# A change to a kernel

A Trainium2 kernel in raw Bass. Each change is traced through the code before it is run; then its result is given, and at the end why.

## The inputs

From the reference program:

~~~python
kernel_name = 'mk_lm_tower_d1_tok_ids1024_r4_4f51e9'
~~~

The reference program's inputs, by name, type and shape:

~~~text
x: int32 [8, 256]
L0_tok_level_emb: float32 [32, 256]
L0_attn_Wq: float32 [256, 256]
L0_attn_bq: float32 [256]
L0_attn_Wk: float32 [256, 256]
L0_attn_bk: float32 [256]
L0_attn_Wv: float32 [256, 256]
L0_attn_bv: float32 [256]
L0_attn_Wo: float32 [256, 256]
L0_attn_bo: float32 [256]
L0_attn_Er: float32 [512, 16]
L0_ffn_norm1_w: float32 [256]
L0_ffn_norm2_w: float32 [256]
L0_ffn_wq: float32 [256, 256]
L0_ffn_wk: float32 [256, 256]
L0_ffn_wv: float32 [256, 256]
L0_ffn_wo: float32 [256, 256]
L0_ffn_router_w: float32 [256, 8]
L0_ffn_sh_gate: float32 [256, 512]
L0_ffn_sh_up: float32 [256, 512]
L0_ffn_sh_down: float32 [512, 256]
L0_ffn_e_gate: float32 [8, 256, 512]
L0_ffn_e_up: float32 [8, 256, 512]
L0_ffn_e_down: float32 [8, 512, 256]
~~~

## The kernel

This version passes the check below. Parts that the changes do not touch are left out, as marked.

~~~python
import concourse.bass as bass
from concourse import mybir
from contextlib import ExitStack
F32 = mybir.dt.float32
F32R = mybir.dt.float32r
BF16 = mybir.dt.bfloat16
I32 = mybir.dt.int32
U32 = mybir.dt.uint32
ALU = mybir.AluOpType
ACT = mybir.ActivationFunctionType
AX = mybir.AxisListType
B, S, D = 8, 256, 256
T = B * S
H, DK = 16, 16
L = 32
E, F = 8, 512
P = 128
NT = T // P
DC = D // P
FC = F // P
QK_SCALE = 1.0 / DK ** 0.5
EMB_SCALE = 0.15
LN_EPS, RMS_EPS = 1e-5, 1e-6
LEFT = (0, 0, 1, 0, 2, 1)
RIGHT = (0, 1, 0, 2, 0, 1)
SLOTS = len(LEFT)
KP = SLOTS * DK
L3 = 3 * L
BP = 2
NPAIR = B // BP
QI = 16
# ... lines 32 to 37 stand in the diff
class Shared:
    pass
def names(n):
    return [str(i) for i in range(n)]
def first(i):
    return isinstance(i, int) and i == 0
class Chain:
    def __init__(self, eng, sem):
        self.eng, self.sem, self.base, self.k, self.trip, self.per = eng, sem, 0, 0, None, 0
    def enter(self, trip, per):
        self.base, self.k, self.trip, self.per = self.base + self.k, 0, trip, per
    def leave(self, trips):
        assert self.k == self.per, self.k
        self.base, self.k, self.trip = self.base + trips * self.per, 0, None
    def __call__(self, ins, apart=None):
        ins.then_inc(self.sem, 1)
        self.k += 1
        done = self.base + self.k
        self.eng.wait_ge(self.sem, done if self.trip is None else self.trip * self.per + done)
        if apart is not None:
            self.eng.sem_inc(apart)
def build_program(nc, a, outs):
    ctx = ExitStack()
    with ctx:
        def sem(name):
            return ctx.enter_context(nc.semaphore(name))
        def kept(name, shape, dt):
            return ctx.enter_context(nc.sbuf_tensor(name, shape, dt))
        g = Shared()
        g.sem = sem
        g.ps = ctx.enter_context(nc.psum_tensor("ps", [P, 8, 512], F32))
        g.identF = kept("identF", [P, P], F32)
        g.identB = kept("identB", [P, P], BF16)
# ... lines 71 to 77 stand in the diff
        g.XS = kept("XS", [P, NT, D], F32)
        g.pick = kept("pick", [P, 2, NT, E], F32)
        g.share = kept("share", [P, NT, 2], F32)
        g.LG = kept("LG", [P, NT, E], F32)
# ... lines 82 to 90 stand in the diff
                    return low.enter_context(nc.sbuf_tensor(name, shape, dt))
                g.WoT = lo("WoT", [P, DC, D], F32)
                g.R3 = lo("R3", [L3, D], BF16)
                g.OH3 = lo("OH3", [L3, (NPAIR + 1) * BP * S], BF16)
                g.ErT = lo("ErT", [KP, 2 * S], BF16)
                g.QT = lo("QT", [L, H, KP], BF16)
                g.ACP = lo("ACP", [L, H, L3], BF16)
# ... lines 98 to 104 left out
def split(eng, do, src, rest, rest2, out):
    do(eng.tensor_copy(out[0], src))
    do(eng.tensor_tensor(rest, src, out[0], ALU.subtract))
    do(eng.tensor_copy(out[1], rest))
    do(eng.tensor_tensor(rest2, rest, out[1], ALU.subtract))
    do(eng.tensor_copy(out[2], rest2))
def tables(nc, g, a):
    sem, ps = g.sem, g.ps
    s_in = [sem("in_" + n) for n in ("tok", "tab", "w", "er", "id", "wo", "bias")]
    s_dve, s_act, s_pool = sem("tab_dve"), sem("tab_act"), sem("tab_pool")
    s_lv, s_lvp, s_ln, s_xt, s_xtc, s_proj, s_sp, s_qkT, s_qkTc, s_ac, s_er, s_erT, s_idb, s_rs, s_zero = (
        sem("tab_" + n) for n in "levels levelsB norm xT xTc proj split qkT qkTc ac er erT idb rstd zero".split())
    with ExitStack() as c:
        def sb(n, sh, dt):
            return c.enter_context(nc.sbuf_tensor("t_" + n, sh, dt))
        tok, tokf = sb("tok", [B, S], I32), sb("tokf", [B, S], F32)
        acc, Dl, nD, rD, zer, lev = (sb(n, [B, S], F32) for n in ("acc", "Dl", "nD", "rD", "zer", "lev"))
        sel, lvl = sb("sel", [B, B, L3], F32), sb("lvl", [L3, 1], F32)
# ... lines 123 to 132 stand in the diff
        er, e1, e2 = sb("er", [P, 4, DK], F32), sb("e1", [P, 4, DK], F32), sb("e2", [P, 4, DK], F32)
# ... lines 134 to 140 stand in the diff
            @block.sync
            def _(sp):
                sp.dma_start(emb[:], a["emb"]).then_inc(s_in[1], 16)
                sp.dma_start(g.identF[:], a["ident"]).then_inc(s_in[4], 16)
                sp.dma_start(tok[:], a["x"]).then_inc(s_in[0], 16)
                sp.dma_start(sel[:], a["sel"]).then_inc(s_in[0], 16)
                sp.dma_start(lvl[:], a["lvl"]).then_inc(s_in[0], 16)
# ... lines 148 to 150 left out
                sp.dma_start(g.xs.rearrange("(n p r) d -> p n (r d)", r=3, p=P), zfill.unsqueeze(1).to_broadcast([P, SLOTS_X // 3, 3 * D])
# ... lines 152 to 154 left out
            def _(act):
                for n, w in enumerate((a["WqT"], a["WkT"], a["WvT"])):
                    act.dma_start(W[:, n], w).then_inc(s_in[2], 16)
                act.dma_start(bias[:], a["bias"]).then_inc(s_in[6], 16)
                act.dma_start(bo[:], a["bo"]).then_inc(s_in[6], 16)
                copy = lambda out, in_: nc.scalar.activation(out, in_, ACT.Copy)
                act.wait_ge(s_xt, 1)
                copy(xT[:], psf[:, 2048:2048 + DC * L].rearrange("p (c l) -> p c l", c=DC)).then_inc(s_xtc, 1)
                act.wait_ge(s_qkT, 1)
                for n in range(2):
                    copy(qkT[:, n].rearrange("p h l -> p (h l)"), ps[0:KP, 5 + n].bitcast(BF16)[:, 0:512]).then_inc(s_qkTc, 1)
                act.wait_ge(s_erT, 1)
                copy(g.ErT[:], ps[0:KP, 4].bitcast(BF16)[:, 0:512]).then_inc(s_act, 1)
# ... lines 168 to 188 left out
            def _(dve):
# ... lines 190 to 198 left out
                V.tensor_copy(g.identB[:], g.identF[:]).then_inc(s_idb, 1)
                V.tensor_scalar(g.negIB[:], g.identF[:], -1.0, None, ALU.mult).then_inc(s_idb, 1)
# ... lines 201 to 221 left out
                for n in range(SLOTS):
                    at = slice(n * DK, (n + 1) * DK)
# ... lines 224 to 236 left out
            def _(pe):
                mm = nc.tensor.matmul
# ... lines 239 to 268 left out
def level_attention(nc, g):
    sem, ps = g.sem, g.ps
    (s_evac, s_mx, s_tr, s_m, s_qp, s_qb, s_ap, s_ab, s_vp, s_vs, s_pv, s_ot, s_ms, s_apart) = (
        sem("la_" + n) for n in ("evac halfmax turned max q_made q_kept a_made a_kept "
                                 "v_made v_kept pv out init apart").split())
    s_built, s_ready, s_exp = ([sem("la_" + n + k) for k in names(2)] for n in ("built", "ready", "exp"))
    NS = 2 * STEPS
    UN = H // 2
    FIRST = ((6, 7), (2, 3))
    with ExitStack() as c:
        def sb(n, sh, dt):
            return c.enter_context(nc.sbuf_tensor("la_" + n, sh, dt))
        def flat(x, pattern):
            return x[:].rearrange(pattern)
        QB = flat(g.V2, "p t h d -> p (t h d)").bitcast(BF16)[0:KP].rearrange("p (f b h i) -> p f b h i", f=2, b=BP, h=H)
        AQ = flat(g.XS, "p t d -> p (t d)").bitcast(BF16)[0:L3].rearrange("p (f b h i) -> p f b h i", f=2, b=BP, h=H)
        rows = flat(g.HS, "p t d -> p (t d)")
        VW = BP * 2 * H * PADV
# ... lines 287 to 293 stand in the diff
            @block.gpsimd
            def _(pool):
                nc.gpsimd.memset(Vs[:, :, :, :, DK:PADV], 0.0).then_inc(s_ms, 1)
                pool.wait_ge(s_ms, 1)
                nc.gpsimd.memset(Vs[:, :, :, :, DK:DK + 1], 1.0).then_inc(s_ms, 1)
            @block.tensor
            def _(pe):
                mm = nc.tensor.matmul
                def make_unit(pair, half, u, made, banks=(6, 7), kept=None):
# ... lines 303 to 305 left out
                    rhs = OHq[:, bass.ds(pair, 1), :, half, :]
                    for k in range(2):
                        last = mm(ps[0:KP, banks[0], k * BP * P:(k + 1) * BP * P], g.QT[:, 2 * u + k], rhs, start=True, stop=True)
# ... lines 309 to 314 left out
                def build(pair, n, jh):
                    half, k = divmod(n % NS, STEPS)
                    q0 = k * QI
                    if n >= 2:
                        pe.wait_ge(s_exp[jh], pair * NS + n - 1)
                    bank = ps[:, 2 * (n % 2) + jh]
# ... lines 321 to 325 left out
                    for i in range(QI):
                        w0 = S - (half * P + q0 + i) + jh * P
                        last = mm(cols[:, :, i], g.ErT[:, w0:w0 + P], q[:, :, q0 + i], start=False, stop=False,
                                  skip_group_check=True)
                    last.then_inc(s_built[jh], 1)
# ... lines 331 to 335 left out
                def subtract_max(pair, n):
                    pe.wait_ge(s_m, pair * NS + n + 1)
                    for jh in range(2):
# ... lines 339 to 341 left out
                        last.then_inc(s_ready[jh], 1)
                def make_values(pair, b):
                    pe.wait_ge(s_vs, pair * BP + b + 1)
                    pe.wait_ge(s_ot, pair * 4 + 1)
# ... lines 346 to 349 left out
                def weigh_values(pair, half, b, groups):
                    if groups[0] == 0:
                        for jh in range(2):
                            pe.wait_ge(s_exp[jh], pair * NS + (half + 1) * STEPS)
                        pe.wait_ge(s_vs, pair * BP + BP + 1)
                        pe.wait_ge(s_ot, pair * 4 + half * 2 + b + 1)
# ... lines 356 to 361 left out
                    if groups[-1] == NG - 1:
                        last.then_inc(s_pv, 1)
# ... lines 364 to 393 left out
            def _(act):
                def keep_unit(half, u, made, bank=7):
                    act.wait_ge(s_ap, made)
                    nc.scalar.activation(AQ[:, half, :, 2 * u:2 * u + 2], ps[0:L3, bank].rearrange("p (h b i) -> p b h i", h=2, b=BP),
                                         ACT.Copy).then_inc(s_ab, 1)
                def copy_half(pair, n):
                    act.wait_ge(s_built[0], pair * NS + n + 1)
                    nc.scalar.activation(SA[:, n % 2], ps[:, 2 * (n % 2)], ACT.Copy).then_inc(s_evac, 1)
                nc.scalar.activation(AQ[0:1, 0, 0, 0, 0:1], g.identF[0:1, 0:1], ACT.Copy).then_inc(s_ab, 1)
                nc.scalar.activation(Vs[0:1, 0, 0, 0, 0:1], g.identF[0:1, 0:1], ACT.Copy).then_inc(s_vs, 1)
                act.wait_ge(s_vs, 1)
# ... lines 405 to 408 left out
                with act.Fori(0, NPAIR) as pair:
                    for n in range(NS):
# ... lines 411 to 414 left out
                        if n < BP:
                            act.wait_ge(s_vp, pair * BP + n + 1)
                            nc.scalar.activation(Vs[:, n, :, :, 0:DK], ps[:, 5].rearrange("p (j h d) -> p j h d", j=2, h=H),
                                                 ACT.Copy).then_inc(s_vs, 1)
                        for jh in range(2):
                            act.wait_ge(s_ready[jh], pair * NS + n + 1)
                            nc.scalar.activation(PT[:, half, jh, :, k * QI:(k + 1) * QI],
                                                 ps[:, 2 * (n % 2) + jh].rearrange("p (h i) -> p h i", i=QI),
                                                 ACT.Exp, scale=QK_SCALE).then_inc(s_exp[jh], 1)
# ... lines 424 to 426 left out
            def _(dve):
# ... lines 428 to 431 left out
                def keep_out(pair, half, b):
                    dve.wait_ge(s_pv, pair * 4 + half * 2 + b + 1)
                    nc.vector.tensor_copy(g.OT[:, bass.ds(pair * 4 + b * 2 + half, 1)], ps[:, 5].rearrange("p (o g i) -> p o g i", o=1, g=NG)
                                          ).then_inc(s_ot, 1)
                nc.vector.memset(QB[0:1, 0, 0, 0, 0:1], 0.0).then_inc(s_qb, 1)
                nc.vector.memset(g.OT[0:1, 0, 0, 0:1], 0.0).then_inc(s_ot, 1)
                dve.wait_ge(s_qb, 1)
                dve.wait_ge(s_ot, 1)
# ... lines 440 to 446 left out
                with dve.Fori(0, NPAIR) as pair:
                    for n in range(NS):
                        half, k = divmod(n, STEPS)
                        dve.wait_ge(s_tr, pair * NS + n + 1)
                        nc.vector.reduce_max(m[:, n % 2], XT.rearrange("p (q j) -> p q j", q=4), AX.X).then_inc(s_m, 1)
# ... lines 452 to 460 left out
GT = 2
GN = NT // GT
GC = GT * P
def pe_turn_rows(nc, pe, g, s, i):
    pe.wait_ge(s.ots, i + 1)
    if not first(i):
        pe.wait_ge(s.at, i)
    for k in range(GT):
        for grp in range(NG):
            last = nc.tensor.transpose(g.ps[:, k, grp * P:(grp + 1) * P], s.OTs[:, k, grp], g.identF[:])
    last.then_inc(s.rows, 1)
def pe_turn_att(nc, pe, g, s, i):
    pe.wait_ge(s.at, i + 1)
# ... lines 474 to 479 left out
def act_keep_att(nc, act, g, s, i, s_h):
# ... lines 481 to 483 left out
    nc.scalar.activation(s.ATT[:], g.ps[:, 2].rearrange("p (c t) -> p c t", c=DC), ACT.Copy).then_inc(s.attc, 1)
def dve_fetch_sums(nc, dve, g, s, i):
    nc.vector.tensor_copy(s.OTs[:], g.OT[:, bass.ds(i * GT, GT)]).then_inc(s.ots, 1)
def dve_divide_heads(nc, dve, g, s, i):
    dve.wait_ge(s.rows, i + 1)
    if not first(i):
        dve.wait_ge(s.at, i)
    rows = g.ps[:, 0:GT].rearrange("p k (h d) -> p (k h) d", d=PADV)
    nc.vector.reciprocal(s.rec[:], rows[:, :, DK]).then_inc(s.recip, 1)
# ... lines 493 to 495 left out
    nc.vector.tensor_tensor(s.AT[:].rearrange("p k (h d) -> p (k h) d", d=DK), rows[:, :, 0:DK],
                            s.rec[:].unsqueeze(2).to_broadcast([P, GT * H, DK]), ALU.mult).then_inc(s.at, 1)
def head_buffers(g, c, nc, tag):
    def sb(n, sh):
        return c.enter_context(nc.sbuf_tensor(tag + n, sh, F32))
    s = Shared()
    s.OTs, s.AT, s.ATT, s.rec = sb("OTs", [P, GT, NG, P]), sb("AT", [P, GT, D]), sb("ATT", [P, DC, GC]), sb("rec", [P, GT * H])
    s.ots, s.rows, s.recip, s.at, s.att, s.attc = (g.sem(tag + n) for n in ("ots", "rows", "recip", "at", "att", "attc"))
    return s
def project(nc, g, a):
    sem, ps = g.sem, g.ps
    (s_h, s_hs, s_var, s_rs, s_x, s_ms, s_r2, s_hn, s_ht, s_htc, s_moved, s_v, s_vk, s_dv, s_half, s_apart) = (
        sem("pj_" + n) for n in "h hs var rs x ms r2 hn ht htc moved v vkept dve half apart".split())
    s_q, s_hi, s_r1, s_mi, s_lo = ([sem("pj_" + n + k) for k in "qk"] for n in ("made_", "high_", "rest_", "mid_", "low_"))
    with ExitStack() as c:
        def sb(n, sh, dt):
            return c.enter_context(nc.sbuf_tensor("pj_" + n, sh, dt))
        s = head_buffers(g, c, nc, "pj_")
        st, mv, half = sb("st", [P, GT, 6], F32), sb("mv", [P, GT, 8], F32), sb("half", [P, GT], F32)
        hn, hT = sb("hn", [P, GT, D], F32), sb("hT", [P, DC, GC], F32)
        w1 = sb("w1", [P, D], F32)
# ... lines 517 to 523 stand in the diff
                sp.dma_start(w1[:], a["w1"]).then_inc(s_moved, 16)
                for n, w in enumerate((a["wq"], a["wk"], a["wv"])):
                    sp.dma_start(W[:, n], w).then_inc(s_moved, 16)
# ... lines 527 to 539 stand in the diff
            def _(pool):
                nc.gpsimd.memset(half[:], -0.5).then_inc(s_half, 1)
                pool.wait_ge(s_half, 1)
                def powers(t):
                    pool.wait_ge(s_var, t + 1)
                    nc.gpsimd.tensor_tensor(mv[:, :, 3], mv[:, :, 2], half[:], ALU.pow).then_inc(s_rs, 1)
                    pool.wait_ge(s_ms, t + 1)
                    nc.gpsimd.tensor_tensor(mv[:, :, 5], mv[:, :, 4], half[:], ALU.pow).then_inc(s_r2, 1)
                def low(i, n):
                    pool.wait_ge(s_mi[n], i + 1)
                    nc.gpsimd.tensor_tensor(parts[:, n, 2], r1[:, n], parts[:, n, 1], ALU.subtract).then_inc(s_lo[n], 1)
                powers(0)
                with pool.Fori(0, GN - 1) as t:
# ... lines 553 to 555 left out
                for n in range(2):
                    low(GN - 1, n)
            @block.tensor
            def _(pe):
                mm = nc.tensor.matmul
# ... lines 561 to 594 left out
                pe.wait_ge(s_moved, 64)
# ... lines 596 to 613 left out
            def _(act):
                def copy(out, in_):
                    return nc.scalar.activation(out, in_, ACT.Copy)
                def residual(i):
                    act.wait_ge(s_h, i + 1)
                    copy(g.HS[:, bass.ds(i * GT, GT)], ps[:, 3].rearrange("p (k d) -> p k d", d=D)).then_inc(s_hs, 1)
                def turned(i):
                    act.wait_ge(s_ht, i + 1)
                    copy(hT[:], ps[:, 4].rearrange("p (c t) -> p c t", c=DC)).then_inc(s_htc, 1)
                def high(i, n):
                    act.wait_ge(s_q[n], i + 1)
                    act.wait_ge(s_moved, i * 32 + 64)
                    copy(parts[:, n, 0], ps[:, 5 + n]).then_inc(s_hi[n], 1)
                def mid(i, n):
                    act.wait_ge(s_r1[n], i + 2)
                    copy(parts[:, n, 1], r1[:, n]).then_inc(s_mi[n], 1)
                def value(i):
                    act.wait_ge(s_v, i + 1)
                    copy(g.V2[:, bass.ds(i * GT, GT)], ps[:, 7].rearrange("p (k h d) -> p k h d", h=H, d=DK)).then_inc(s_vk, 1)
# ... lines 633 to 657 left out
            def _(dve):
                V = nc.vector
                do = Chain(dve, s_dv)
                def rest(i, n):
                    dve.wait_ge(s_hi[n], i + 1)
                    V.tensor_tensor(r1[:, n], ps[:, 5 + n], parts[:, n, 0], ALU.subtract).then_inc(s_r1[n], 1)
# ... lines 664 to 685 left out
                for n in range(2):
                    V.memset(parts[0:1, n, 0, 0:1], 0.0).then_inc(s_r1[n], 1)
# ... lines 688 to 694 left out
                dve.wait_ge(s_moved, 64)
# ... lines 696 to 705 left out
                    rest(t, 1)
                with dve.Fori(0, GN - 3) as t:
                    do.enter(t, 2 + 2 * GT)
                    trip(t, True, True)
                do.leave(GN - 3)
                trip(GN - 3, True, False)
# ... lines 712 to 844 stand in the diff
        sem("rt_" + n) for n in "in h x2 var r2 hn ht htc h2 logits lkept dve half kept apart".split())
    with ExitStack() as c:
        def sb(n, sh, dt):
            return c.enter_context(nc.sbuf_tensor("rt_" + n, sh, dt))
        s = head_buffers(g, c, nc, "rt_")
        st, mv, half = sb("st", [P, GT, 6], F32), sb("mv", [P, GT, 6], F32), sb("half", [P, GT], F32)
        X2, hn, hT = sb("X2", [P, GT, D], F32), sb("hn", [P, GT, D], F32), sb("hT", [P, DC, GC], F32)
        w2, W, rw = sb("w2", [P, D], F32), sb("W", [P, DC, D], F32), sb("rw", [P, DC, E], F32)
        with nc.Block() as block:
            @block.sync
            def _(sp):
                for o, i in ((W, a["wo"]), (w2, a["w2"]), (rw, a["rw"])):
# ... lines 857 to 861 left out
            def _(pool):
                nc.gpsimd.memset(half[:], -0.5).then_inc(s_half, 1)
                pool.wait_ge(s_half, 1)
                with pool.Fori(0, GN) as t:
# ... lines 866 to 868 left out
                    nc.gpsimd.tensor_copy(g.XS[:, bass.ds(t * GT, GT)], hn[:]).then_inc(s_kept, 1)
            @block.tensor
            def _(pe):
                mm = nc.tensor.matmul
# ... lines 873 to 886 left out
                def logits(i):
# ... lines 888 to 892 left out
                    last.then_inc(s_lg, 1)
# ... lines 894 to 913 left out
            def _(act):
                def turned(i):
                    act.wait_ge(s_ht, i + 1)
                    nc.scalar.activation(hT[:], ps[:, 4].rearrange("p (c t) -> p c t", c=DC), ACT.Copy).then_inc(s_htc, 1)
                    act.wait_ge(s_htc, i + 1)
                    nc.scalar.activation(g.H2T[:, :, bass.ds(i * GC, GC)], hT[:], ACT.Copy).then_inc(s_h2, 1)
# ... lines 920 to 928 left out
            def _(dve):
                V = nc.vector
                do = Chain(dve, s_dv)
                def moments(i):
# ... lines 933 to 935 left out
                    V.tensor_tensor(X2[:], ps[:, 3].rearrange("p (k d) -> p k d", d=D), g.XS[:, bass.ds(i * GT, GT)], ALU.add).then_inc(s_x2, 1)
# ... lines 937 to 951 left out
                def keep_logits(i):
                    dve.wait_ge(s_lg, i + 1)
                    V.tensor_copy(g.LG[:, bass.ds(i * GT, GT)], ps[:, 5, 0:GT * E].rearrange("p (k e) -> p k e", e=E)).then_inc(s_lgk, 1)
# ... lines 955 to 971 left out
                with dve.Fori(0, GN - 3) as t:
                    do.enter(t, 3 + 2 * GT)
                    trip(t, True, True)
                do.leave(GN - 3)
                trip(GN - 3, True, False)
                trip(GN - 2, False, False)
                keep_logits(GN - 1)
def experts(nc, g, a, outs):
    sem, ps = g.sem, g.ps
    (s_hid, s_sil, s_act_, s_y, s_acc, s_out, s_c, s_m, s_cnt, s_dv, s_pos, s_sc) = (
        sem("ex_" + n) for n in "hidden silu act y acc out consts member count dve places scattered".split())
# ... lines 983 to 989 stand in the diff
    s_o = [sem("out" + n) for n in names(2)]
    NS = SLOTS_X
    with ExitStack() as c:
        def sb(n, sh, dt):
            return c.enter_context(nc.sbuf_tensor("ex_" + n, sh, dt))
        WG, WU, WD = sb("WG", [P, E, DC, F], F32), sb("WU", [P, E, DC, F], F32), sb("WD", [P, E, FC, D], F32)
        SG, SU, SD = g.SG, g.SU, g.SD
        sil, hidS = sb("sil", [P, 2, 512], F32), sb("hidS", [P, FC, 512], F32)
        v8, ix, es = sb("v8", [P, NT, E], F32), sb("ix", [P, NT, E], U32), sb("es", [P, NT, E], F32)
        fx, p, ed, iota = sb("fx", [P, NT, 2], F32), sb("p", [P, NT, 4], F32), sb("ed", [P, NT], F32), sb("iota", [P, E], F32)
        before, ones, place, tile_no = sb("before", [P, P], F32), sb("ones", [P, P], BF16), sb("place", [P, E, NT], F32), sb("tile_no", [1, NS, E], F32)
        befB, mem = sb("befB", [P, P], BF16), sb("mem", [P, E, NT], BF16)
        tot, run, cnt, base = sb("tot", [P, E, NT], F32), sb("run", [P, E, NT], F32), sb("cnt", [P, E], F32), sb("base", [P, E], F32)
        zer, tl, incl, cmp_ = sb("zer", [P, E * NT], F32), sb("tl", [P, E], F32), sb("incl", [P, E], F32), sb("cmp", [P, E, NT], F32)
        pos, pp, pf, pidx = sb("pos", [P, E, NT], F32), sb("pp", [P, NT, E], F32), sb("pf", [P, 2, NT], F32), sb("pidx", [P, 2, NT], U32)
        ce, ef, eid = sb("ce", [1, NS, E], F32), sb("ef", [1, NS], F32), sb("eid", [1, NS], I32)
# ... lines 1006 to 1008 left out
        G = hidS[:].rearrange("p r (n d) -> p r n d", n=2)
        ov = outs.rearrange("(t p) d -> t p d", p=P)
        with nc.Block() as block:
            @block.sync
            def _(sp):
                for o, i in ((before, "before"), (place, "place"), (tile_no, "tile_no"), (iota, "iota")):
# ... lines 1015 to 1021 stand in the diff
                def load_slot(s, n):
                    sp.wait_ge(s_xT, s - 1)
                    sp.dma_start(XR[:, n], g.xs[bass.ds(s * P, P)]).then_inc(s_x[n], 16)
                def store_slot(s, n):
                    sp.wait_ge(s_yk, s + 2)
                    sp.dma_start(g.ys[bass.ds(s * P, P)], Y[:, n]).then_inc(s_yst[n], 16)
                load_slot(2, 0)
                with sp.Fori(0, NS // 2 - 1) as t:
# ... lines 1030 to 1038 left out
            def _(pool):
                pool.wait_ge(s_pos, 1)
                for t in range(NT):
                    for n in range(2):
                        nc.gpsimd.indirect_dma_start(out=g.xs, out_offset=bass.IndirectOffsetOnAxis(ap=pidx[:, n, t:t + 1], axis=0),
                                                     in_=g.XS[:, t], in_offset=None).then_inc(s_sc, 16)
                for n in range(2):
                    pool.wait_ge(s_yst[n], (NS - n + 1) // 2 * 16 + 16)
                for t in range(NT):
                    if t >= RING:
                        pool.wait_ge(s_fin, 2 * (t - RING + 1))
                    for n in range(2):
                        nc.gpsimd.indirect_dma_start(out=G[:, t % RING, n], out_offset=None, in_=g.ys,
                                                     in_offset=bass.IndirectOffsetOnAxis(ap=pidx[:, n, t:t + 1], axis=0)).then_inc(s_ga[t % RING], 16)
            @block.tensor
            def _(pe):
                mm = nc.tensor.matmul
# ... lines 1056 to 1064 left out
                def down(tg):
# ... lines 1066 to 1068 left out
                    for k in range(4):
                        for f in range(FC):
                            last = mm(ps[:, 4 + k // 2, (k % 2) * D:(k % 2 + 1) * D], hidS[:, f, k * P:(k + 1) * P], SD[:, f], start=f == 0, stop=f == 3)
# ... lines 1072 to 1074 left out
                for tg in range(4):
                    if tg < 3:
                        up(tg + 1, (0,))
                    down(tg)
                    if tg == 0:
                        pe.wait_ge(s_m, 2)
                        memf = mem[:].rearrange("p e t -> p (e t)")
                        mm(ps[:, 7, 0:P], befB[:], memf, start=True, stop=True)
                        mm(ps[:, 7, P:2 * P], ones[:], memf, start=True, stop=True).then_inc(s_cnt, 1)
# ... lines 1084 to 1091 stand in the diff
                    pe.wait_ge(s_x[x_done[0]], x_done[1])
                    if x_done[2]:
                        pe.wait_ge(s_xTc, s)
                    for cc in range(DC):
                        last = nc.tensor.transpose(ps[:, 6, cc * P:(cc + 1) * P], XR[:, x_done[0], cc * P:(cc + 1) * P], g.identF[:])
                    last.then_inc(s_xT, 1)
                def gate_up(s, n, e):
                    pe.wait_ge(s_xTc, s + 1)
                    for w, bk, s_done in ((flatG, 0, s_g), (flatU, 2, s_u)):
                        for cc in range(DC):
                            last = mm(ps[:, bk + n], xT[:, n, cc], w[:, bass.ds(e + cc * F, F)], start=cc == 0, stop=cc == 1)
# ... lines 1103 to 1132 left out
            def _(act):
                A = nc.scalar.activation
                for n in range(4 * FC):
                    if n == FC:
                        act.wait_ge(s_d, 1)
                        A(es[:], es[:], ACT.Exp).then_inc(s_e, 1)
                        act.wait_ge(s_dd, 1)
                        A(ed[:], ed[:], ACT.Exp).then_inc(s_ee, 1)
# ... lines 1141 to 1143 left out
                    A(sil[:, n % 2], ps[:, 2 * (n % 2)], ACT.Silu).then_inc(s_sil, 1)
                def rows_gate(s, n):
                    act.wait_ge(s_xT, s + 1)
                    A(xT[:, n], ps[:, 6, 0:D].rearrange("p (c i) -> p c i", c=DC), ACT.Copy).then_inc(s_xTc, 1)
                    act.wait_ge(s_g, s + 1)
                    A(sl[:, n], ps[:, n], ACT.Silu).then_inc(s_si, 1)
# ... lines 1150 to 1157 left out
            def _(dve):
# ... lines 1159 to 1173 left out
                def picks():
                    V.tensor_tensor(es[:], v8[:], v8[:, :, 0:1].to_broadcast([P, NT, E]), ALU.subtract).then_inc(s_d, 1)
# ... lines 1176 to 1259 left out
def kernel(**inputs):
# ... lines 1261 to 1263 left out
    def given(name):
        return np.asarray(inputs[name])
    def rows(w):
        return np.ascontiguousarray(w.reshape(DC, P, -1).transpose(1, 0, 2))
    sel = np.zeros((B, B, L3), np.float32)
    sel[np.arange(B), np.arange(B)] = 1
    arrays = dict(
        before=np.triu(np.ones((P, P), np.float32), 1),
        place=np.ascontiguousarray(np.broadcast_to(P * np.arange(NT, dtype=np.float32), (P, E, NT))),
        tile_no=np.repeat(np.arange(SLOTS_X, dtype=np.float32), E).reshape(1, SLOTS_X, E),
        x=given("x"), sel=sel, lvl=(np.arange(L3) % L).astype(np.float32)[:, None].copy(),
        iota=np.ascontiguousarray(np.broadcast_to(np.arange(E, dtype=np.float32), (P, E))),
        er=np.ascontiguousarray(given("L0_attn_Er")[::-1].reshape(4, P, DK).transpose(1, 0, 2)), emb=given("L0_tok_level_emb"),
        ident=np.eye(P, dtype=np.float32), bo=np.ascontiguousarray(np.broadcast_to(given("L0_attn_bo"), (L, D))),
        bias=np.ascontiguousarray(np.broadcast_to(np.stack([given("L0_attn_b" + k) for k in "qkv"]), (L, 3, D))),
# ... lines 1279 to 1285 stand in the diff
    aps = {n: nc.dram_tensor("in_" + n, v.shape, mybir.dt.from_np(v.dtype), kind="ExternalInput").ap() for n, v in arrays.items()}
    out = nc.dram_tensor("out", [T, D], F32, kind="ExternalOutput").ap()
    build_program(nc, aps, out)
    r = run_bass_kernel_spmd(nc, [{"in_" + n: v for n, v in arrays.items()}], core_ids=[0])
    return r.results[0]["out"].reshape(B, S, D)
~~~

## The check

Each version is built for the chip and then run in the instruction-level simulator with its race detector on. The run must end, and the outputs must be finite and agree with the reference within bounds. A version can fail by a data race, a semaphore race, a deadlock, NaN or inf, wrong values, a read of memory that it has not written, or a refusal by the build. The simulator fills memory that was never written with NaN and refuses most reads of bytes that still belong to an earlier tile.

## Change 1, to the kernel above

~~~diff
--- before.py
+++ after.py
@@ -32,6 +32,9 @@
 STEPS = P // QI
 COLS = BP * H * QI
 PADV = 32
+RB = 3
+ARENA = 4 * H * S
+QK_WORDS = RB * H * S
 SLOTS_X = (2 * T + E * (P - 1)) // P
 RING = 4
 NG = H // 4
@@ -71,7 +74,7 @@
         g.negIB = kept("negIB", [P, P], BF16)
         g.xs = nc.dram_tensor("expert_in", [SLOTS_X * P, D], F32, kind="Internal").ap()
         g.ys = nc.dram_tensor("expert_out", [SLOTS_X * P, D], F32, kind="Internal").ap()
-        g.qd = nc.dram_tensor("qk_parts", [2, 3, D, T], BF16, kind="Internal").ap()
+        g.qd = nc.dram_tensor("qk_parts", [2, B, 3, D, S], BF16, kind="Internal").ap()
         g.HS = kept("HS", [P, NT, D], F32)
         g.V2 = kept("V2", [P, NT, H, DK], F32)
         g.H2T = g.V2[:].rearrange("p t h d -> p (t h d)").rearrange("p (c t) -> p c t", c=DC)
@@ -82,9 +85,10 @@
         g.SG, g.SU = kept("SG", [P, DC, F], F32), kept("SU", [P, DC, F], F32)
         g.SD = kept("SD", [P, FC, D], F32)
         g.s_sw, g.s_zd = sem("shared_w"), sem("zeroed")
-        g.s_ld = [sem("fa_load" + n) for n in names(2)]
+        g.s_ld = [sem("fa_load" + n) for n in names(RB)]
         with ExitStack() as mid:
-            g.QK = mid.enter_context(nc.sbuf_tensor("QK", [KP, 2, 2, H, S], BF16))
+            g.A = mid.enter_context(nc.sbuf_tensor("arena", [P, ARENA], F32))
+            g.QK = g.A[0:KP + 1, 0:QK_WORDS].bitcast(BF16).rearrange("p (r k h t) -> p r k h t", r=RB, k=2, h=H)
             g.OT = mid.enter_context(nc.sbuf_tensor("OT", [P, NT, NG, P], F32))
             with ExitStack() as low:
                 def lo(name, shape, dt):
@@ -123,10 +127,9 @@
         emb, xt, bo = sb("emb", [L, D], F32), sb("xt", [L, D], F32), sb("bo", [L, D], F32)
         st, mv, half = sb("st", [L, 6], F32), sb("mv", [L, 4], F32), sb("half", [L, 1], F32)
         xT = sb("xT", [P, DC, L], F32)
-        W = sb("W", [P, 3, DC, D], F32)
+        W = g.A[:, 0:3 * DC * D].rearrange("p (n c d) -> p n c d", n=3, c=DC)
         zfill = g.SG[:].rearrange("p c f -> p (c f)")[:, 0:3 * D]
-        bias, tab = sb("bias", [L, 3, D], F32), sb("tab", [L, 3, D], F32)
-        r1, r2 = sb("r1", [L, 3, D], F32), sb("r2", [L, 3, D], F32)
+        bias, tab, r1, r2 = (g.A[0:L, (6 + 3 * k) * D:(9 + 3 * k) * D].rearrange("p (n d) -> p n d", n=3) for k in range(4))
         parts = [sb("part" + i, [L, 3, D], BF16) for i in names(3)]
         KT = sb("KT", [L, H, KP], BF16)
         qkT = sb("qkT", [KP, 2, H, L], BF16)
@@ -134,7 +137,7 @@
         eparts = [sb("epart" + i, [P, 4, DK], BF16) for i in names(3)]
         EP = sb("EP", [P, 4, SLOTS, DK], BF16)
         ac, a1, a2 = sb("ac", [L, H, L], F32), sb("a1", [L, H, L], F32), sb("a2", [L, H, L], F32)
-        rr, rr1, rr2 = sb("rr", [L, D], F32), sb("rr1", [L, D], F32), sb("rr2", [L, D], F32)
+        rr, rr1, rr2 = (g.A[0:L, (18 + k) * D:(19 + k) * D] for k in range(3))
         rparts = sb("rparts", [L, 3, D], BF16)
         psf = ps[:].rearrange("p a b -> p (a b)")
         with nc.Block() as block:
@@ -287,7 +290,7 @@
         Vs = rows[:, 0:VW].rearrange("p (b j h d) -> p b j h d", b=BP, j=2, h=H)
         SA, SM = (rows[:, VW + k * COLS:VW + (k + 1) * COLS].bitcast(BF16).rearrange("p (n c) -> p n c", n=2) for k in range(2))
         m = sb("m", [P, 2, 4], BF16)
-        PT = sb("PT", [P, 2, 2, BP * H, P], F32)
+        PT = g.A[:].rearrange("p (f j h i) -> p f j h i", f=2, j=2, h=BP * H)
         OHq = g.OH3[0:L].rearrange("p (q b f i) -> p q b f i", b=BP, f=2, i=P)
         XT = ps[:, 4].bitcast(BF16)[:, 0:512]
         with nc.Block() as block:
@@ -517,7 +520,7 @@
         W = sb("W", [P, 3, DC, D], F32)
         r1 = sb("r1", [P, 2, DC * GC], F32)
         parts = sb("parts", [P, 2, 3, DC * GC], BF16)
-        qd = g.qd.rearrange("k a (m p) t -> k p (a m) t", p=P)
+        qd = g.qd.rearrange("k b a (m p) t -> k p b (a m) t", p=P)
         with nc.Block() as block:
             @block.sync
             def _(sp):
@@ -527,13 +530,19 @@
                 def store(t):
                     for k in range(2):
                         sp.wait_ge(s_lo[k], t + 1)
-                        sp.dma_start(qd[k, :, :, bass.ds(t * GC, GC)], parts[:, k].rearrange("p a (m t) -> p (a m) t", m=DC)).then_inc(s_moved, 16)
+                        sp.dma_start(qd[k, :, bass.ds(t, 1)], parts[:, k].rearrange("p a (m t) -> p (a m) t", m=DC).unsqueeze(1)).then_inc(s_moved, 16)
                 for t in range(2):
                     store(t)
-                sp.wait_ge(s_moved, 64 + 2 * 32)
-                for b in range(2):
-                    load_packed(g, sp, b, b)
-                with sp.Fori(2, GN) as t:
+                for b in range(RB):
+                    sp.wait_ge(s_moved, 64 + (b + 2) * 32)
+                    if b == 0:
+                        load_packed(g, sp, 0, 0)
+                        store(2)
+                    elif b == 1:
+                        load_packed(g, sp, 1, 1)
+                        store(3)
+                load_packed(g, sp, 2, 2)
+                with sp.Fori(4, GN) as t:
                     store(t)
                 sp.wait_ge(s_moved, 64 + GN * 32)
             @block.gpsimd
@@ -712,133 +721,136 @@
                 trip(GN - 2, False, False)
                 for n in range(2):
                     rest(GN - 1, n)
-def load_packed(g, sp, b, par):
-    src = g.qd.rearrange("k a (h d) t -> k a d h t", d=DK)
+def load_packed(g, sp, b, ring):
     for k, side in enumerate((LEFT, RIGHT)):
         for n in range(SLOTS):
-            sp.dma_start(g.QK[n * DK:(n + 1) * DK, par, k], src[k, side[n], :, :, bass.ds(b * S, S)]).then_inc(g.s_ld[par], 16)
+            sp.dma_start(g.QK[n * DK:(n + 1) * DK, ring, k], g.qd[k, b, side[n]].rearrange("(d h) t -> d h t", h=H)).then_inc(g.s_ld[ring], 16)
 def full_attention(nc, g):
     sem, ps = g.sem, g.ps
-    (s_sc, s_max, s_lg, s_exp, s_pv, s_ot, s_vs, s_pad) = (sem("fa_" + n) for n in "scores max less exp pv out values pad".split())
+    (s_sc, s_max, s_mt, s_mtc, s_row, s_lg, s_exp, s_pv, s_ot, s_vs, s_pad) = (
+        sem("fa_" + n) for n in "scores max turned minus row less exp pv out values pad".split())
     s_ld, QK = g.s_ld, g.QK
     HP = H // 2
+    PAIRS = B * HP
+    HALF = HP // 2
+    LEAD = HP
+    LOADED = 2 * SLOTS * 16
     with ExitStack() as c:
         def sb(n, sh, dt):
             return c.enter_context(nc.sbuf_tensor("fa_" + n, sh, dt))
         m = sb("m", [P, 2, H, 2], BF16)
-        PT = sb("PT", [P, 2, 4, 2, S], F32)
+        MT = sb("MT", [H, 2, P], BF16)
+        PT = g.A[:, QK_WORDS:].rearrange("p (r k j i) -> p r k j i", r=2, k=4, j=2)
         Vs = sb("Vs", [P, 2, 2, H, PADV], F32)
+        MX = ps[0:H, 7].bitcast(BF16)[:, 0:P]
         with nc.Block() as block:
             @block.sync
             def _(sp):
-                with sp.Fori(0, B // 2 - 1) as t:
-                    for par in range(2):
-                        sp.wait_ge(s_lg, (2 * t + par + 1) * HP)
-                        load_packed(g, sp, 2 * t + 2 + par, par)
+                for b in range(RB, B):
+                    sp.wait_ge(s_lg, (b - RB + 1) * HP)
+                    load_packed(g, sp, b, b % RB)
             @block.tensor
             def _(pe):
                 mm = nc.tensor.matmul
-                def scores(b, par, h):
-                    if h >= 2:
-                        pe.wait_ge(s_max, b * H + h - 1)
-                    for half in range(2):
-                        last = mm(ps[:, h % 2, half * S:(half + 1) * S], QK[:, par, 0, h, half * P:(half + 1) * P], QK[:, par, 1, h],
-                                  start=True, stop=True)
-                    last.then_inc(s_sc, 1)
-                def less_max(b, par, hp):
-                    if hp >= 2:
-                        pe.wait_ge(s_exp, b * HP + hp - 1)
-                    pe.wait_ge(s_max, b * H + 2 * hp + 2)
+                def scores(x):
+                    b, hp = divmod(x, HP)
+                    if hp == 0:
+                        pe.wait_ge(s_ld[b % RB], (b // RB + 1) * LOADED)
+                    for h in (2 * hp, 2 * hp + 1):
+                        if b * H + h >= 2:
+                            pe.wait_ge(s_max, b * H + h - 1)
+                        for half in range(2):
+                            last = mm(ps[:, h % 2, half * S:(half + 1) * S], QK[0:KP, b % RB, 0, h, half * P:(half + 1) * P], QK[0:KP, b % RB, 1, h],
+                                      start=True, stop=True)
+                        last.then_inc(s_sc, 1)
+                def turn_max(q):
+                    b, hh = divmod(q, 2)
+                    pe.wait_ge(s_max, (q + 1) * H // 2)
+                    nc.tensor.transpose(MX, m[:, b % 2, hh * H // 2:(hh + 1) * H // 2].rearrange("p h f -> p (h f)"), g.identB[:]).then_inc(s_mt, 1)
+                def less_max(x):
+                    b, hp = divmod(x, HP)
+                    q = x // HALF
+                    if x % HALF == 0:
+                        pe.wait_ge(s_row, (q + 1) * 16)
+                    if x >= 2:
+                        pe.wait_ge(s_exp, x - 1)
                     for k in range(2):
                         h = 2 * hp + k
-                        bank = ps[:, 2 + 2 * (hp % 2) + k]
                         for jh in range(2):
-                            mm(bank[:, jh * S:(jh + 1) * S], QK[:, par, 1, h, jh * P:(jh + 1) * P], QK[:, par, 0, h],
-                               start=jh == 0, stop=False, skip_group_check=True)
-                        for jh in range(2):
-                            for half in range(2):
-                                at = jh * S + half * P
-                                last = mm(bank[:, at:at + P], m[:, par, h, half:half + 1].to_broadcast([P, P]), g.negIB[:],
-                                          start=False, stop=True, skip_group_check=True)
+                            last = mm(ps[:, 2 + 2 * (x % 2) + k, jh * S:(jh + 1) * S], QK[:, b % RB, 1, h, jh * P:(jh + 1) * P], QK[:, b % RB, 0, h],
+                                      start=True, stop=True)
                     last.then_inc(s_lg, 1)
-                def weigh(b, par, grp):
-                    pe.wait_ge(s_exp, b * HP + 2 * grp + 2)
-                    if grp % 2 == 0:
-                        pe.wait_ge(s_ot, b * 2 + grp // 2 + 1)
+                def weigh(y):
+                    b, grp = divmod(y, NG)
+                    if grp == 0:
+                        pe.wait_ge(s_vs, b + 1)
+                    pe.wait_ge(s_exp, 2 * y + 2)
+                    if y % 2 == 0 and y:
+                        pe.wait_ge(s_ot, y // 2)
                     for jh in range(2):
                         for k in range(4):
-                            last = mm(ps[32 * k:32 * k + PADV, 6 + grp // 2, (grp % 2) * S:(grp % 2 + 1) * S],
-                                      Vs[:, par, jh, 4 * grp + k], PT[:, grp % 2, k, jh], start=jh == 0, stop=jh == 1, skip_group_check=True)
+                            last = mm(ps[32 * k:32 * k + PADV, 6, (y % 2) * S:(y % 2 + 1) * S],
+                                      Vs[:, b % 2, jh, 4 * grp + k], PT[:, y % 2, k, jh], start=jh == 0, stop=jh == 1, skip_group_check=True)
                     last.then_inc(s_pv, 1)
-                def begin(b, par, loaded):
-                    pe.wait_ge(s_ld[par], loaded)
-                    for h in range(2):
-                        scores(b, par, h)
-                LOADED = 2 * SLOTS * 16
-                def sequence(t, par, more):
-                    b = 2 * t + par
-                    for h in (2, 3):
-                        scores(b, par, h)
-                    pe.wait_ge(s_vs, b + 1)
-                    for hp in range(HP):
-                        less_max(b, par, hp)
-                        for h in (2 * hp + 4, 2 * hp + 5):
-                            if h < H:
-                                scores(b, par, h)
-                        if hp % 2 == 0 and hp:
-                            weigh(b, par, hp // 2 - 1)
-                    if more:
-                        begin(b + 1, 1 - par, (t + 1 + par) * LOADED)
-                    weigh(b, par, NG - 1)
-                begin(0, 0, LOADED)
-                pe.wait_ge(s_pad, 2)
-                with pe.Fori(0, B // 2 - 1) as t:
-                    for par in range(2):
-                        sequence(t, par, True)
-                sequence(B // 2 - 1, 0, True)
-                sequence(B // 2 - 1, 1, False)
+                for x in range(LEAD):
+                    scores(x)
+                    if x == HALF:
+                        turn_max(0)
+                pe.wait_ge(s_pad, 3)
+                for x in range(PAIRS):
+                    less_max(x)
+                    if x + LEAD < PAIRS:
+                        scores(x + LEAD)
+                    if x % HALF == 0 and x // HALF + 1 < 2 * B:
+                        turn_max(x // HALF + 1)
+                    if x % 2 == 0 and x:
+                        weigh(x // 2 - 1)
+                weigh(PAIRS // 2 - 1)
             @block.gpsimd
             def _(pool):
+                nc.gpsimd.memset(QK[KP:KP + 1, :, 1].rearrange("p r h t -> p r (h t)"), 1.0).then_inc(s_pad, 1)
                 nc.gpsimd.memset(Vs[:, :, :, :, DK:PADV], 0.0).then_inc(s_pad, 1)
-                pool.wait_ge(s_pad, 1)
+                pool.wait_ge(s_pad, 2)
                 nc.gpsimd.memset(Vs[:, :, :, :, DK:DK + 1], 1.0).then_inc(s_pad, 1)
+                for b in range(B):
+                    if b >= 2:
+                        pool.wait_ge(s_pv, (b - 1) * NG)
+                    nc.gpsimd.tensor_copy(Vs[:, b % 2, :, :, 0:DK], g.V2[:, 2 * b:2 * b + 2]).then_inc(s_vs, 1)
             @block.scalar
             def _(act):
-                with act.Fori(0, B // 2) as t:
-                    for par in range(2):
-                        b = 2 * t + par
-                        nc.scalar.activation(Vs[:, par, :, :, 0:DK], g.V2[:, bass.ds(2 * b, 2)], ACT.Copy).then_inc(s_vs, 1)
-                        for hp in range(HP):
-                            act.wait_ge(s_lg, b * HP + hp + 1)
-                            if hp >= 4:
-                                act.wait_ge(s_pv, b * NG + hp // 2 - 1)
-                            grp, k = hp // 2, 2 * (hp % 2)
-                            nc.scalar.activation(PT[:, grp % 2, k:k + 2], ps[:, 2 + 2 * (hp % 2):4 + 2 * (hp % 2)].rearrange("p k (j i) -> p k j i", j=2),
-                                                 ACT.Exp, scale=QK_SCALE).then_inc(s_exp, 1)
+                def max_row(q):
+                    b, hh = divmod(q, 2)
+                    act.wait_ge(s_mt, q + 1)
+                    nc.scalar.activation(MT[:, q % 2], MX, ACT.Copy, scale=-1.0).then_inc(s_mtc, 1)
+                    act.wait_ge(s_mtc, q + 1)
+                    if q:
+                        act.wait_ge(s_row, q * 16)
+                    act.dma_start(QK[KP:KP + 1, b % RB, 0, hh * H // 2:(hh + 1) * H // 2].rearrange("p h (f i) -> p (h f) i", f=2),
+                                  MT[:, q % 2]).then_inc(s_row, 16)
+                def keep_out(z):
+                    b, two = divmod(z, 2)
+                    act.wait_ge(s_pv, 2 * z + 2)
+                    nc.scalar.activation(g.OT[:, 2 * b:2 * b + 2, 2 * two:2 * two + 2], ps[:, 6].rearrange("p (g f i) -> p f g i", g=2, f=2),
+                                         ACT.Copy).then_inc(s_ot, 1)
+                max_row(0)
+                for x in range(PAIRS):
+                    act.wait_ge(s_lg, x + 1)
+                    y = x // 2
+                    if x % 2 == 0 and y >= 2:
+                        act.wait_ge(s_pv, y - 1)
+                    nc.scalar.activation(PT[:, y % 2, 2 * (x % 2):2 * (x % 2) + 2], ps[:, 2 + 2 * (x % 2):4 + 2 * (x % 2)].rearrange("p k (j i) -> p k j i", j=2),
+                                         ACT.Exp, scale=QK_SCALE).then_inc(s_exp, 1)
+                    if x % HALF == 0 and x // HALF + 1 < 2 * B:
+                        max_row(x // HALF + 1)
+                    if x % 4 == 0 and x:
+                        keep_out(x // 4 - 1)
+                keep_out(PAIRS // 4 - 1)
             @block.vector
             def _(dve):
-                def keep_out(b, x):
-                    dve.wait_ge(s_pv, b * NG + 2 * x + 2)
-                    nc.vector.tensor_copy(g.OT[:, bass.ds(2 * b, 2), 2 * x:2 * x + 2], ps[:, 6 + x].rearrange("p (g f i) -> p f g i", g=2, f=2)
-                                          ).then_inc(s_ot, 1)
-                for n in range(2):
-                    nc.vector.memset(m[0:1, n, 0, 0:1], 0.0).then_inc(s_ot, 1)
-                dve.wait_ge(s_ot, 2)
-                def sequence(t, par, before):
-                    b = 2 * t + par
-                    for h in range(H):
-                        dve.wait_ge(s_sc, b * H + h + 1)
-                        nc.vector.reduce_max(m[:, par, h], ps[:, h % 2].rearrange("p (f j) -> p f j", f=2), AX.X).then_inc(s_max, 1)
-                        if h == 1 and before:
-                            keep_out(b - 1, 1)
-                        if h == 13:
-                            keep_out(b, 0)
-                sequence(0, 0, False)
-                sequence(0, 1, True)
-                with dve.Fori(1, B // 2) as t:
-                    for par in range(2):
-                        sequence(t, par, True)
-                keep_out(B - 1, 1)
+                for x in range(B * H):
+                    b, h = divmod(x, H)
+                    dve.wait_ge(s_sc, x + 1)
+                    nc.vector.reduce_max(m[:, b % 2, h], ps[:, h % 2].rearrange("p (f j) -> p f j", f=2), AX.X).then_inc(s_max, 1)
 def route(nc, g, a):
     sem, ps = g.sem, g.ps
     (s_in, s_h, s_x2, s_var, s_r2, s_hn, s_ht, s_htc, s_h2, s_lg, s_lgk, s_dv, s_half, s_kept, s_apart) = (
@@ -983,7 +995,7 @@
     (s_xT, s_xTc, s_g, s_u, s_si, s_h, s_hT, s_hTc, s_yd, s_yk, s_fin) = (
         sem("slot_" + n) for n in "xT xTc gate up silu hid hidT hidTc down ykept sum".split())
     s_d, s_e, s_dd, s_ee = (sem("top_" + n) for n in "diff exp diff2 exp2".split())
-    s_w = [sem("ex_w" + n) for n in names(E)]
+    s_w = sem("ex_w")
     s_x = [sem("slot_x" + n) for n in names(2)]
     s_yst = [sem("slot_stored" + n) for n in names(2)]
     s_ga = [sem("pick" + n) for n in names(RING)]
@@ -1015,7 +1027,7 @@
                     sp.dma_start(o[:], a[i]).then_inc(s_c, 16)
                 for e in range(E):
                     for o, i in ((WG, "e_gate"), (WU, "e_up"), (WD, "e_down")):
-                        sp.dma_start(o[:, e], a[i][e].rearrange("(c p) f -> p c f", p=P)).then_inc(s_w[e], 16)
+                        sp.dma_start(o[:, e], a[i][e].rearrange("(c p) f -> p c f", p=P)).then_inc(s_w, 16)
                 sp.wait_ge(s_sc, NT * 2 * 16)
                 for n in range(2):
                     sp.dma_start(XR[:, n], g.xs[n * P:(n + 1) * P]).then_inc(s_x[n], 16)
@@ -1084,8 +1096,7 @@
                     if tg < 3:
                         up(tg + 1, range(1, FC))
                 pe.wait_ge(s_acc, 4)
-                for e in range(E):
-                    pe.wait_ge(s_w[e], 48)
+                pe.wait_ge(s_w, 48 * E)
                 pe.wait_ge(s_pos, 2)
                 flatG, flatU, flatD = (w[:].rearrange("p e c f -> p (e c f)") for w in (WG, WU, WD))
                 def turn_x(s, x_done):
@@ -1279,7 +1290,8 @@
         w1=np.ascontiguousarray(np.broadcast_to(given("L0_ffn_norm1_w"), (P, D))),
         w2=np.ascontiguousarray(np.broadcast_to(given("L0_ffn_norm2_w"), (P, D))),
         **{k + "T": rows(given("L0_attn_" + k).T) for k in ("Wq", "Wk", "Wv", "Wo")},
-        **{k: rows(given("L0_ffn_" + k)) for k in ("wq", "wk", "wv", "wo")},
+        **{k: rows(given("L0_ffn_" + k).reshape(D, H, DK).transpose(0, 2, 1).reshape(D, D)) for k in ("wq", "wk")},
+        **{k: rows(given("L0_ffn_" + k)) for k in ("wv", "wo")},
         rw=rows(given("L0_ffn_router_w")),
         **{k: given("L0_ffn_" + k) for k in ("sh_gate", "sh_up", "sh_down", "e_gate", "e_up", "e_down")})
     nc = bacc.Bacc("TRN2", target_bir_lowering=False, num_devices=1)
~~~

### Trace

1. The hunks, in order.
- Constants: `RB = 3`, `ARENA = 4096` fp32 words, `QK_WORDS = 12288`.
- `g.qd` becomes `[2, B, 3, D, S]`.
- `g.s_ld` has 3 semaphores; new tensor `arena` `[P, ARENA]`; `g.QK` becomes a 97-partition bf16 view of `g.A`.
- `tables`: `W`, `bias`, `tab`, `r1`, `r2`, `rr*` become views of `g.A`.
- `level_attention`: `PT` becomes all of `g.A`.
- `project`: new `qd` view; the `store`/`load_packed` order and the `s_moved` waits on SP change.
- `load_packed`: source rows read as `(d h)`.
- `full_attention`: unrolled; new `MT`, `MX` (bank 7), `s_mt`, `s_mtc`, `s_row`; the max goes into row `KP` of `QK`; `Vs` copy moves to GpSimd, `keep_out` to ScalarE.
- `experts`: one `s_w`.
- Host: columns of `wq`, `wk` permuted.

2. Sizes. Step 1 misstates `ARENA`: 4·16·256 = 16384 words, 64 KiB a partition. `QK` takes 3·2·16·256 bf16 = 12288 words. Attention `PT` needs 2·4·2·256 = 4096 words, and 16384 − 12288 = 4096. Level `PT` needs 2·2·32·128 = 16384. In `tables`, `W` covers 0..6D, the four triples 6D..18D, `rr*` 18D..21D: disjoint. The arena replaces `QK` (32 KiB) and absorbs `PT` (64 KiB in `level_attention`, 16 KiB in `full_attention`). `project` grows by 32 KiB and `full_attention` by about 16 KiB; the full total cannot be formed, as lines 98 to 104 are left out.

3. Semaphore count. Added: one `s_ld`, `s_mt`, `s_mtc`, `s_row`; removed: seven `s_w`. Net −3. `pe.wait_ge(s_w, 48 * E)` waits for 384, the sum of all 24 DMAs, so only full completion meets it.

4. `s_moved` in the passing version. Four weight DMAs give 64; `store(t)` adds 32. `high(i, n)` waits `i * 32 + 64` before overwriting `parts`, which means stores 0..i−1 done. `store(i)` waits `s_lo[k] >= i + 1`, which follows `mid`, `rest` and `high(i)`. So store i cannot issue before the count `64 + 32·i` has been seen by ScalarE: no later store can fill that count. The old SP wait for 128 came after exactly two issued stores.

5. `s_moved` on SP after the change.
- `store(0)`, `store(1)` issue; the possible total is 128.
- b = 0: wait 128, met only by both stores; `load_packed(0, 0)`, `store(2)`.
- b = 1: wait 64 + 96 = 160, three stores issued; `load_packed(1, 1)`, `store(3)`.
- b = 2: wait 192, four stores issued; `load_packed(2, 2)` reads batch 2, written by `store(2)`.
- `Fori(4, 8)` issues the rest; last wait 64 + 256 = 320.
Each wait equals the total of what SP has issued. `GC` = 256 = `S` and `GN` = 8 = `B`, so store t is batch t. No cycle: `store(3)` needs `high(3)`, which needs 160, given by `store(2)`.

6. Layout. Host column d·16 + h holds old column h·16 + d. `qd` row `m·128 + p` is that column, and `(d h) t -> d h t` reads it back as `[16, 16, 256]`, matching `QK[n*DK:(n+1)*DK, ring, k]`. The lines of `project` that use `W` are left out.

7. Ring reloads. Batch b ≥ 3 waits `s_lg >= (b − 2)·8`, so all `less_max` of batch b − 3 are complete; `scores` of that batch precede them, and the Trainium skill page "PSUM — Partial Sum Buffer" states that matmuls complete in program order. PE waits `s_ld[b % 3] >= (b // 3 + 1)·192`: b = 3 gives 384, b = 6 gives 576. The next load on a ring cannot issue until PE has passed that wait. `scores(24)` (batch 3) is issued after `less_max(16)`, long after `s_lg` = 8.

8. Row `KP`. Side 1 is set to 1.0 by the first memset; PE waits `s_pad >= 3`, the total. `pool.wait_ge(s_pad, 2)` is the total of the two before it. Partition 96 is a quadrant start. Side 0: `max_row(q)` writes 8 heads × 256; `less_max(x)` waits `s_row >= (q + 1)·16` at x = 4q. `s_row` DMA q waits `q·16` first, so one is in flight at a time. Is the row overwritten while read? DMA for batch b follows `s_mt`, from a transpose issued after `less_max` of batch b − 3. `MT` `[16, 128]` rows `(h f)` match the destination `(h f) i`. The destination is `[1, 16, 128]` on one partition with steps inside the row; whether the builder takes the differing rank is not visible. The bf16 −max is the same value the `negIB` matmul subtracted.

9. `MX` and `MT`. `turn_max(q)` waits only `s_max >= 8(q + 1)`. Is `MX` rewritten before ScalarE copies turn q − 1? For q ≥ 1, `turn_max(q)` follows `less_max(4(q − 1))`, which waited `s_row >= q·16`; DMA q − 1 followed `s_mtc >= q`. Closed. `MT[:, q % 2]` was read by DMA q − 2; ScalarE waited `s_row >= (q − 1)·16` in `max_row(q − 1)`, covering it. Output is bf16, unit step, 128 even elements: a legal transpose.

10. Progress. `turn_max(0)` after `scores(4)` needs `s_max` 8: heads 0..7 issued. `turn_max(1)` at x = 0 needs 16: heads to 17 issued. x = 4: `turn_max(2)` needs 24; `scores(12)` reached head 25. x = 56: `turn_max(15)` needs 128; but `scores(x + 8)` last ran at x = 55, pair 63, heads 126, 127. Met. On ScalarE, `max_row(q)` follows exp(4q − 4) and needs only PE work at that x.

11. `m` reuse. DVE writes `m[:, b % 2, h]` after `s_sc`. Batch 2 head 0 is `scores(16)` at x = 8; `turn_max(0)` and `turn_max(1)` (x = 0) precede it on PE, and the `s_sc` increment comes from a later matmul. Ordered. Scores bank `h % 2` waits `s_max >= b·H + h − 1`.

12. Banks 2 to 5 and `PT`. `less_max(x)` waits `s_exp >= x − 1`: exp(x − 2) done. Both `jh` matmuls have `start=True`, nothing accumulates. Exp(x) for even x waits `s_pv >= y − 1`: weigh(y − 2) done; the odd x follows on the same engine. `weigh(y)` at x = 2y + 2 waits exps 2y, 2y + 1.

13. Bank 6, now alone. `weigh(y)` for even y waits `s_ot >= y/2`: `keep_out(y/2 − 1)` done. The two priming memsets on `s_ot` are gone, and the count agrees. `keep_out(z)` waits `s_pv >= 2z + 2`. z = 0 sits on ScalarE after exp(4) and `max_row(2)`; it needs weigh(1), at PE x = 4 after `turn_max(2)`, needing `s_exp` 4. weigh(2) at x = 6 needs `s_ot` 1: available. Exp(4) needs `s_pv` 1, from x = 2. Last: weigh(30) at x = 62 needs `s_ot` 15, `keep_out(14)` at x = 60 needs weigh(29), PE x = 60. Odd y starts a group in the same bank after the even group ended; bits clear, data stay.

14. `Vs` on GpSimd. Copy b waits `s_pv >= (b − 1)·4`: batch b − 2 weighed. It writes `0:DK`, disjoint from the memsets. `weigh` waits `s_vs >= b + 1`. Both operands are SBUF.

15. Arena reuse across phases. `load_packed` overwrites level `PT` from a later Block; attention `PT` is written before read. The arena is one tensor name throughout.

16. Weighing. No fault follows from the printed lines. The riskiest new access is the DMA into row `KP` and the rewrite of `MX`, closed by `pe.wait_ge(s_row, (q + 1) * 16)`. Remaining doubt lies in SBUF space in `project` and the DMA shapes. The version is expected to pass.

Verdict before the run: it passes the check (chance of passing: 66 in 100).

### Result

The version failed with a data race.

~~~text
RaceCondition: Serialization hazard (Pool instruction with Q7 core 0 writing SBUF partitions 96-111 then Pool instruction with Q7 core 6 writing SBUF partitions 96-111): the earlier instruction is Pool instruction #65 and engine Pool is only synchronized with Pool instructions through #64 when the current instruction issues; two Q7 cores both reading, or both writing, the same 16 SBUF partitions at the same time can corrupt data and hang the Pool engine (seen on trn2 hardware). Make the Pool engine wait for the earlier instruction's completion before it issues the current one.
Earlier instruction:
I-3908 :  PL Memset out=[dt.bfloat16@arena_set+3149824:[[32768, 1], [8192, 3], [1, 4096]]] mode=Const constant=16256  update:S[fa_pad]++1
Current instruction:
I-3909 :  PL Memset out=[dt.float32@fa_Vs_set+16:[[2048, 128], [32, 64], [1, 16]]] mode=Const constant=0  update:S[fa_pad]++1
~~~

## Trying a fix

Both instructions are in the Pool block of `full_attention`. The earlier one, #65, I-3908, is the new memset of `QK[KP:KP + 1, :, 1]` to 1.0. Its operand starts at partition 96, and Q7 cores are counted from there, so core 0 serves partitions 96-111. The current one, I-3909, clears `Vs[:, :, :, :, DK:PADV]` from partition 0, so core 6 serves 96-111. The Pool engine is synchronized only through #64: the first wait, `pool.wait_ge(s_pad, 2)`, stands after both. Step 8 checked totals and the quadrant, not this pair. The change put the row memset first without a wait. A repair can wait for its completion before the `Vs` memset; `s_pad` >= 1 counts exactly that. The other Pool compute instructions of this block start at partition 0 too, but they stand behind `pool.wait_ge(s_pad, 2)`, which covers the row memset, so they need no further wait for it.

~~~diff
--- before.py
+++ after.py
@@ -810,4 +810,5 @@
             def _(pool):
                 nc.gpsimd.memset(QK[KP:KP + 1, :, 1].rearrange("p r h t -> p r (h t)"), 1.0).then_inc(s_pad, 1)
+                pool.wait_ge(s_pad, 1)
                 nc.gpsimd.memset(Vs[:, :, :, :, DK:PADV], 0.0).then_inc(s_pad, 1)
                 pool.wait_ge(s_pad, 2)
~~~

The second memset now issues only after the first has completed, so cores 0 and 6 no longer meet on partitions 96-111. The count stays 3: the new wait needs 1, the next needs 2, and PE still needs 3. No space or cycle is added. The remaining risk is a second fault behind this one, in the row DMA, the `MX` reuse or the numerical values, none of which shows a fault in the printed code. Chance of passing: 85 in 100.

The patched version passed the check.

The patched version passed the check: the one wait was enough, and no second fault lay behind it; it was not run on a chip. The patch cures the fault with real ordering, since the `Vs` memset issues only after the row memset has completed. It gives up only the overlap of those two memsets. No other printed pair of Pool compute instructions needs the same wait.

## Why change 1 failed

The deciding rule comes from the message: two Q7 cores may not both write, or both read, one group of 16 partitions at once, even on disjoint bytes. Before the change, the block's first Pool instruction was the `Vs` memset, and its Pool operands all started at partition 0. The Trainium skill page "GPSIMD Engine Reference" agrees that consecutive Pool instructions are no barrier between cores. The message reports corruption and hangs on trn2.

The trace in hindsight. Step 8 reached the new memset and closed it with "`pool.wait_ge(s_pad, 2)` is the total of the two before it. Partition 96 is a quadrant start." That wait orders only the third memset and what follows it behind the first two. No step looked at the pair itself, as if back-to-back Pool writes to different tensors needed no order.

Step 14 called the copy "disjoint from the memsets". Disjoint bytes alone do not close a pair of Pool instructions in which different Q7 cores share partitions. The copy and the `Vs` memsets are safe in this respect because all start at partition 0, so each core keeps its own partitions.

Step 1 misread `ARENA` as 4096 words; step 2 corrected it to 16384. Step 16's "No fault follows from the printed lines" is false: both memsets and the missing wait stand in the diff. The doubts it named, SBUF space and the DMA shapes, did not come true: the patched version leaves both as they were and passes.

To carry over. When a change adds or moves a GpSimd compute instruction, count the Q7 cores from the start partition of each operand, and do the same for the Pool compute instructions that can still be running beside it. Where two different cores would both read, or both write, the same 16 partitions, look for a completion wait between the instructions, even if the tensors differ. Where the same core serves the shared partitions in both, this rule asks for no wait.
